# A change to a kernel

A Trainium2 kernel in Tile for eight cores. Each change is traced through the code before it is run; then its result is given, and at the end why.

## The reference

~~~python
import numpy as np
import jax
import jax.numpy as jnp
def _softmax(x, axis=-1):
    return jax.nn.softmax(x, axis=axis)
def _gelu(x):
    return jax.nn.gelu(x, approximate=True)
def _silu(x):
    return jax.nn.silu(x)
def _sigmoid(x):
    return jax.nn.sigmoid(x)
def _layernorm(x, axis=-1, eps=1e-5):
    m = jnp.mean(x, axis=axis, keepdims=True)
    v = jnp.var(x, axis=axis, keepdims=True)
    return (x - m) / jnp.sqrt(v + eps)
def _scatter_add(tgt, idx, src, axis=0):
    return tgt.at[idx].add(src)
def _segment_sum(src, seg, n):
    return jax.ops.segment_sum(src, seg, n)
kernel_name = 'mk_adj_resnorm_d2_adj_64_15752b'
def setup_float32(seed: int = 0):
    np.random.seed(seed)
    _w = jnp.asarray
    def _rec_inputs():
        import jax
        import jax.numpy as jnp
        _gk = jax.random.key(0)
        x = -0.0005207 + 1.001 * jax.random.normal(jax.random.fold_in(_gk, 1), (16, 1024, 64), jnp.float32)
        _w = (1.0 + jnp.arange(1024, dtype=jnp.float32)) ** -0.5
        _w = _w / _w.mean()
        _pij = jnp.clip(0.015625 * _w[:, None] * _w[None, :], 0.0, 1.0)
        _a = jax.random.uniform(jax.random.fold_in(_gk, 2), (1024, 1024)) < _pij
        _a = jnp.logical_or(_a, jnp.swapaxes(_a, -1, -2))
        _a = jnp.logical_or(_a, jnp.eye(1024, dtype=bool))
        _af = _a.astype(jnp.float32)
        _af = _af * jax.random.uniform(jax.random.fold_in(_gk, 3), (1024, 1024), jnp.float32, 0.05, 1)
        adj = _af
        return x, adj
    x, adj = _rec_inputs()
    def _L0_gnn_setup():
        import jax, jax.numpy as jnp
        import numpy as np
        B, N, C_IN, C_OUT = (16, 2048, 64, 64)
        key = jax.random.key(0)
        ks = jax.random.split(key, 7)
        scale = 1.0 / np.sqrt(C_IN)
        return {'x': jax.random.normal(ks[0], (B, N, C_IN), dtype=jnp.float32), 'adj': jax.random.uniform(ks[1], (N, N), dtype=jnp.float32), 'Wq': jax.random.normal(ks[2], (C_OUT, C_IN), dtype=jnp.float32) * scale, 'bq': jax.random.normal(ks[3], (C_OUT,), dtype=jnp.float32) * scale, 'Wk': jax.random.normal(ks[4], (C_OUT, C_IN), dtype=jnp.float32) * scale, 'bk': jax.random.normal(ks[5], (C_OUT,), dtype=jnp.float32) * scale, 'Wv': jax.random.normal(ks[6], (C_OUT, C_IN), dtype=jnp.float32) * scale}
    _L0_gnn_all = _L0_gnn_setup()
    _L0_gnn_in = {k: v for k, v in _L0_gnn_all.items() if k in ('Wq', 'bq', 'Wk', 'bk', 'Wv', )}
    del _L0_gnn_all
    def _L1_gnn_setup():
        import jax, jax.numpy as jnp
        import numpy as np
        B, N, IN_SIZE, K, OUT = (32, 2048, 64, 2, 64)
        NUM_MATRICES = 2 * K + 1
        key = jax.random.key(0)
        k1, k2, k3, k4 = jax.random.split(key, 4)
        inputs_and_state = jax.random.normal(k1, (B, N, IN_SIZE), dtype=jnp.float32)
        support0 = jax.random.uniform(k2, (N, N), dtype=jnp.float32) / N
        support1 = jax.random.uniform(k3, (N, N), dtype=jnp.float32) / N
        fan_in, fan_out = (IN_SIZE * NUM_MATRICES, OUT)
        std = 1.414 * np.sqrt(2.0 / (fan_in + fan_out))
        weight = jax.random.normal(k4, (fan_in, fan_out), dtype=jnp.float32) * std
        bias = jnp.zeros((OUT,), dtype=jnp.float32)
        return {'inputs_and_state': inputs_and_state, 'support0': support0, 'support1': support1, 'weight': weight, 'bias': bias}
    _L1_gnn_all = _L1_gnn_setup()
    _L1_gnn_in = {k: v for k, v in _L1_gnn_all.items() if k in ('weight', 'bias', )}
    del _L1_gnn_all
    return {
        "x": x,
        "adj": adj,
        "L0_gnn_Wq": _L0_gnn_in["Wq"],
        "L0_gnn_bq": _L0_gnn_in["bq"],
        "L0_gnn_Wk": _L0_gnn_in["Wk"],
        "L0_gnn_bk": _L0_gnn_in["bk"],
        "L0_gnn_Wv": _L0_gnn_in["Wv"],
        "L1_gnn_weight": _L1_gnn_in["weight"],
        "L1_gnn_bias": _L1_gnn_in["bias"],
    }
def reference_float32(x, adj, L0_gnn_Wq, L0_gnn_bq, L0_gnn_Wk, L0_gnn_bk, L0_gnn_Wv, L1_gnn_weight, L1_gnn_bias):
    import jax
    import jax.numpy as jnp
    def _L0_gnn_ref(x, adj, Wq, bq, Wk, bk, Wv):
        import jax, jax.numpy as jnp
        import numpy as np
        B, N, C_IN, C_OUT = (16, 2048, 64, 64)
        Q = jnp.einsum('bnc,oc->bno', x, Wq) + bq
        K = jnp.einsum('bnc,oc->bno', x, Wk) + bk
        V = jnp.einsum('bnc,oc->bno', x, Wv)
        score = jnp.einsum('bnc,bmc->bnm', Q, K)
        score = jax.nn.softmax(score, axis=1)
        score = jnp.einsum('bnm,mc->bnc', score, adj)
        out = jnp.einsum('bnm,bmc->bnc', score, V)
        return out
    def _L1_gnn_ref(inputs_and_state, support0, support1, weight, bias):
        import jax, jax.numpy as jnp
        import numpy as np
        B, N, IN_SIZE, K, OUT = (32, 2048, 64, 2, 64)
        NUM_MATRICES = 2 * K + 1
        x0 = inputs_and_state
        x_stack = [x0]
        for support in (support0, support1):
            x1 = jnp.einsum('ij,bjk->bik', support, x0)
            x_stack.append(x1)
            x_prev, x_curr = (x0, x1)
            for _ in range(2, K + 1):
                x2 = 2.0 * jnp.einsum('ij,bjk->bik', support, x_curr) - x_prev
                x_stack.append(x2)
                x_prev, x_curr = (x_curr, x2)
        x_cat = jnp.concatenate(x_stack, axis=-1)
        out = jnp.einsum('bnf,fo->bno', x_cat, weight) + bias
        return out
    x = _layernorm(x + _L0_gnn_ref(x, adj, L0_gnn_Wq, L0_gnn_bq, L0_gnn_Wk, L0_gnn_bk, L0_gnn_Wv), axis=-1)
    x = _layernorm(x + _L1_gnn_ref(x, adj, adj, L1_gnn_weight, L1_gnn_bias), axis=-1)
    return x
def setup_inputs():
    return {k: jnp.asarray(v).astype(jnp.bfloat16) for k, v in setup_float32(0).items()}
def reference(**inputs):
    out = reference_float32(**{k: v.astype(jnp.float32) for k, v in inputs.items()})
    return jax.tree.map(lambda v: v.astype(jnp.bfloat16), out)
~~~

## The kernel

This version passes the check below.

~~~python
from concourse import mybir
import concourse.bass as bass
from concourse.masks import make_identity
F32 = mybir.dt.float32
BF = mybir.dt.bfloat16
ACT = mybir.ActivationFunctionType
ALU = mybir.AluOpType
AX = mybir.AxisListType
def input_shard_spec():
    return {"x": (("core_a", "core_b", "hbm"), None, None)}
def kernel(tc, ins, outs):
    nc = tc.nc
    E = mybir.EngineType
    with (
        tc.tile_pool(name="const", bufs=1) as cp,
        tc.tile_pool(name="data", bufs=1) as dp,
        tc.tile_pool(name="small", bufs=2) as sp,
        tc.tile_pool(name="psS", bufs=2, space=bass.MemoryType.PSUM) as psS,
        tc.tile_pool(name="psA", bufs=1, space=bass.MemoryType.PSUM) as psA,
        tc.tile_pool(name="psM", bufs=3, space=bass.MemoryType.PSUM) as psM,
    ):
        adjT = dp.tile([128, 8, 8, 128], BF, name="adjT")
        every = [dp.tile([128, 8, 512], BF, name=f"every{b}") for b in range(2)]
        with (
            tc.collective(replica_groups=[list(range(8))], shared_outs=[adjT[:], every[0][:], every[1][:]], sems=3) as cc,
            tc.manual_schedule(engines={E.PE, E.DVE, E.Activation}),
        ):
            body(tc, ins, outs, cc, cp, dp, sp, psS, psA, psM, adjT, every)
def body(tc, ins, outs, cc, cp, dp, sp, psS, psA, psM, adjT, every):
    nc = tc.nc
    x, adj = ins["x"], ins["adj"]
    wq, wk, bk, wv = (ins["L0_gnn_" + k] for k in ("Wq", "Wk", "bk", "Wv"))
    w1, b1 = ins["L1_gnn_weight"], ins["L1_gnn_bias"]
    out = outs[0]
    ident = cp.tile([128, 128], BF, name="ident")
    make_identity(nc, ident[:])
    x_sb = dp.tile([128, 2, 8, 64], BF, name="x_sb")
    wqk = cp.tile([64, 3, 64], BF, name="wqk")
    bk_sb = cp.tile([64, 1], BF, name="bk_sb")
    w1_sb = cp.tile([128, 5, 64], BF, name="w1_sb")
    bias_bc = cp.tile([128, 64], BF, name="bias_bc")
    adj_sb = dp.tile([128, 1024], BF, name="adj_sb")
    xv = x.rearrange("b (p t) c -> p b t c", t=8)
    nc.sync.dma_start(out=x_sb[:, 0], in_=xv[:, 0])
    nc.scalar.dma_start(out=wqk[:, 0, :], in_=wq[:, :])
    nc.scalar.dma_start(out=wqk[:, 1, :], in_=wk[:, :])
    nc.sync.dma_start(out=bk_sb[:, 0:1], in_=bk[:].rearrange("(p f) -> p f", f=1))
    pid = nc.sync.partition_id()
    nc.sync.dma_start(out=adj_sb[:], in_=adj.rearrange("(p t) m -> p t m", t=8)[:, bass.ds(pid, 1), :].rearrange("p t m -> p (t m)"))
    nc.sync.dma_start(out=wqk[:, 2, :], in_=wv[:, :])
    nc.sync.dma_start(out=x_sb[:, 1], in_=xv[:, 1])
    nc.scalar.preload_act_table_set("natural_log_exp_and_others")
    w1v = w1.rearrange("(k c) o -> c k o", c=64)
    nc.gpsimd.dma_start(out=w1_sb[0:64], in_=w1v)
    nc.gpsimd.dma_start(out=w1_sb[64:128], in_=w1v)
    nc.gpsimd.dma_start(out=bias_bc[:], in_=b1[:].rearrange("(f c) -> f c", f=1).broadcast_to([128, 64]))
    cen = cp.tile([128, 128], BF, name="cen")
    nc.vector.memset(cen[:], 0.0)
    nc.vector.memset(cen[0:64, 0:64], -1.0 / 64)
    nc.vector.memset(cen[64:128, 64:128], -1.0 / 64)
    onesblk = cp.tile([128, 2], BF, name="onesblk")
    nc.vector.memset(onesblk[:], 0.0)
    nc.vector.memset(onesblk[0:64, 0:1], 1.0 / 64)
    nc.vector.memset(onesblk[64:128, 1:2], 1.0 / 64)
    eps = cp.tile([128, 1], F32, name="eps")
    nc.vector.memset(eps[:], 1e-5)
    wvblk = cp.tile([128, 128], BF, name="wvblk")
    nc.vector.memset(wvblk[:], 0.0)
    w3blk = cp.tile([128, 3, 128], BF, name="w3blk")
    nc.vector.memset(w3blk[:], 0.0)
    nc.vector.tensor_add(cen[:], cen[:], ident[:])
    at = cp.tile([128, 128], BF, name="at")
    dvec = cp.tile([128, 1], F32, name="dvec")
    xt = [dp.tile([128, 512], BF, name=f"xt{b}") for b in range(2)]
    gt = [dp.tile([128, 1024], BF, name=f"gt{b}") for b in range(2)]
    v_sb = dp.tile([128, 8, 2, 64], BF, name="v_sb")
    negm = cp.tile([128, 2, 8], F32, name="negm")
    ssum = cp.tile([128, 2, 8], F32, name="ssum")
    rsum = cp.tile([128, 2, 8], F32, name="rsum")
    Ex = dp.tile([128, 2, 8, 1024], BF, name="Ex")
    us = dp.tile([128, 2, 8, 64], BF, name="us")
    u1 = dp.tile([128, 8, 64], F32, name="u1")
    def transpose_x(b):
        pst = psM.tile([128, 4, 128], BF, name="mm")
        for i in range(4):
            nc.tensor.transpose(pst[:, i, :], x_sb[:, b, 2 * i : 2 * i + 2, :].rearrange("p h c -> p (h c)"), ident[:])
        nc.vector.tensor_copy(xt[b][:], pst[:].rearrange("a t p -> a (t p)"))
    def g_proj(b):
        for h in range(2):
            psg = psM.tile([128, 512], F32, name="mm")
            nc.tensor.matmul(psg[:], lhsT=at[64 * h : 64 * h + 64, :], rhs=xt[b][64 * h : 64 * h + 64, :], start=True, stop=True)
            if h == 0 and b == 0:
                nc.vector.tensor_scalar(gt[b][:, 0:512], psg[:], dvec[:, 0:1], None, op0=ALU.add)
            else:
                nc.scalar.activation(gt[b][:, 512 * h : 512 * h + 512], psg[:], ACT.Identity, bias=dvec[:, 0:1])
    def v_proj(b):
        psv = psM.tile([128, 8, 64], F32, name="mm")
        for i in range(4):
            nc.tensor.matmul(psv[:, 2 * i : 2 * i + 2], lhsT=xt[b][:, 128 * i : 128 * i + 128], rhs=wvblk[:], start=True, stop=True, skip_group_check=True)
        nc.scalar.copy(v_sb[:, :, b], psv[:])
    S = {}
    def s_mm(b, t):
        S[b, t] = ps = psS.tile([128, 1024], F32, name="S")
        col = 512 * (t % 2) + 128 * (t // 2)
        for h in range(2):
            hs = slice(64 * h, 64 * h + 64)
            nc.tensor.matmul(ps[:, 512 * h : 512 * h + 512], lhsT=gt[b][hs, col : col + 128], rhs=xt[b][hs, :], start=True, stop=True)
    def s_max(b, t):
        nc.vector.tensor_reduce(negm[:, b, t : t + 1], S[b, t][:], axis=AX.X, op=ALU.max, negate=True)
    def s_exp(b, t):
        nc.scalar.activation(Ex[:, b, t, :], S[b, t][:], ACT.Exp, bias=negm[:, b, t : t + 1], accum_out=ssum[:, b, t : t + 1])
    def score(b, t):
        s_mm(b, t)
        s_max(b, t)
        s_exp(b, t)
    transpose_x(0)
    psw = psM.tile([128, 512], F32, name="mm")
    for h in range(2):
        hs = slice(64 * h, 64 * h + 64)
        nc.tensor.matmul(psw[hs, 0:128], lhsT=wqk[:, 1], rhs=wqk[:, 0].unsqueeze(1).broadcast_to([64, 2, 64]), start=True, stop=True, skip_group_check=True)
    nc.scalar.copy(at[:], psw[:, 0:128])
    for h in range(2):
        hs = slice(64 * h, 64 * h + 64)
        nc.tensor.matmul(psw[hs, 192:193], lhsT=wqk[:, 0], rhs=bk_sb[:], start=True, stop=True, skip_group_check=True)
    nc.vector.tensor_copy(dvec[:], psw[:, 192:193])
    g_proj(0)
    s_mm(0, 0)
    s_max(0, 0)
    s_exp(0, 0)
    s_mm(0, 1)
    pt = psM.tile([128, 8, 128], BF, name="mm")
    for tm in range(8):
        nc.tensor.transpose(pt[:, tm, :], adj_sb[:, tm::8], ident[:])
    slot = dp.tile([128, 1024], BF, name="slot")
    nc.vector.tensor_copy(slot[:], pt[:].rearrange("m t n -> m (t n)"))
    inc = cc.remote_dma_broadcast_einops(adjT[:].rearrange("m r t n -> m r (t n)"), slot[:], remote_sem=cc.sems[0], repeat="R p f -> S p R f")
    cc.wait_inc(cc.sems[0], inc, acquire=[adjT[:]])
    s_max(0, 1)
    s_exp(0, 1)
    score(0, 2)
    transpose_x(1)
    score(0, 3)
    psw2 = psM.tile([128, 512], F32, name="mm")
    for h in range(2):
        hs = slice(64 * h, 64 * h + 64)
        nc.tensor.matmul(psw2[hs, 0:64], lhsT=wqk[:, 2], rhs=cen[0:64, 0:64], start=True, stop=True, skip_group_check=True)
        nc.vector.tensor_copy(wvblk[hs, hs], psw2[hs, 0:64])
    g_proj(1)
    score(0, 4)
    v_proj(0)
    v_proj(1)
    score(0, 5)
    w3 = cp.tile([128, 3, 64], F32, name="w3")
    w24 = cp.tile([128, 64], F32, name="w24")
    nc.gpsimd.tensor_add(w24[:], w1_sb[:, 2], w1_sb[:, 4])
    nc.gpsimd.tensor_add(w3[:, 0], w24[:], w24[:])
    nc.gpsimd.tensor_add(w3[:, 1], w1_sb[:, 1], w1_sb[:, 3])
    nc.gpsimd.tensor_sub(w3[:, 2], w1_sb[:, 0], w24[:])
    for h in range(2):
        hs = slice(64 * h, 64 * h + 64)
        nc.gpsimd.tensor_add(w3[hs, 2], w3[hs, 2], ident[hs, hs])
    w3m = cp.tile([128, 4], F32, name="w3m")
    nc.vector.tensor_reduce(w3m[:, 0:3], w3[:], axis=AX.X, op=ALU.add)
    nc.vector.tensor_reduce(w3m[:, 3:4], bias_bc[:], axis=AX.X, op=ALU.add)
    nc.vector.tensor_scalar_mul(w3m[:], w3m[:], 1.0 / 64)
    for k in range(3):
        for h in range(2):
            hs = slice(64 * h, 64 * h + 64)
            nc.gpsimd.tensor_scalar(w3blk[hs, k, hs], w3[hs, k], w3m[hs, k : k + 1], None, op0=ALU.subtract)
    bias_c = cp.tile([128, 64], F32, name="bias_c")
    nc.gpsimd.tensor_scalar(bias_c[:], bias_bc[:], w3m[:, 3:4], None, op0=ALU.subtract)
    ob = [dp.tile([128, 8, 64], BF, name=f"o{b}") for b in range(2)]
    acc = [None, None]
    def u_proj(half):
        pu = psM.tile([128, 4, 2, 64], F32, name="mm")
        for k in range(4):
            for tm in range(8):
                nc.tensor.matmul(pu[:, k], lhsT=adjT[:, 4 * half + k, tm, :], rhs=v_sb[:, tm], start=tm == 0, stop=tm == 7, skip_group_check=True)
        ts = slice(4 * half, 4 * half + 4)
        nc.vector.tensor_tensor(us[:, 0, ts], pu[:, :, 0], rsum[:, 0, ts].unsqueeze(2).broadcast_to([128, 4, 64]), op=ALU.mult)
        nc.scalar.copy(u1[:, ts], pu[:, :, 1])
    def attend_mm(b, t):
        if t == 0:
            acc[b] = psA.tile([128, 512], F32, name="acc")
            nc.tensor.matmul(acc[b][:], lhsT=cen[:], rhs=xt[b][:], start=True, stop=False, skip_group_check=True)
        for h in range(2):
            nc.tensor.matmul(acc[b][64 * h : 64 * h + 64, :], lhsT=us[:, b, t], rhs=Ex[:, b, t, 512 * h : 512 * h + 512], start=False, stop=t == 7, skip_group_check=True)
    def tail(b):
        a = acc[b]
        yc = sp.tile([128, 512], BF, name="yc")
        sq = sp.tile([128, 512], BF, name="sq")
        nc.vector.tensor_copy(yc[:], a[:])
        nc.scalar.activation(sq[:], a[:], ACT.Square)
        yield
        psv = psM.tile([128, 8], F32, name="mm")
        for i in range(4):
            nc.tensor.matmul(psv[:, 2 * i : 2 * i + 2], lhsT=sq[:, 128 * i : 128 * i + 128], rhs=onesblk[:], start=True, stop=True, skip_group_check=True)
        lnv = sp.tile([128, 8], F32, name="lnv")
        rstd = sp.tile([128, 8], F32, name="rstd")
        nc.scalar.activation(lnv[:], psv[:], ACT.Ln, bias=eps[:, 0:1])
        nc.scalar.activation(rstd[:], lnv[:], ACT.Exp, scale=-0.5)
        rb = rstd[:].unsqueeze(2).broadcast_to([128, 8, 64])
        zs = []
        for k in range(3):
            pz = psM.tile([128, 8, 64], F32, name="mm")
            for i in range(4):
                nc.tensor.matmul(pz[:, 2 * i : 2 * i + 2], lhsT=yc[:, 128 * i : 128 * i + 128], rhs=w3blk[:, k], start=True, stop=True, skip_group_check=True)
            z = sp.tile([128, 8, 64], BF if k == 0 else F32, name=f"z{k}")
            nc.vector.tensor_tensor(z[:], pz[:], rb, op=ALU.mult)
            zs.append(z)
            yield
        z2, z1, z0f = zs
        z0 = sp.tile([128, 8, 64], BF, name="z0b")
        nc.gpsimd.tensor_tensor(z0[:], z0f[:], bias_c[:].unsqueeze(1).broadcast_to([128, 8, 64]), op=ALU.add)
        a_sb = sp.tile([128, 8, 64], BF, name="a_sb")
        for g in range(2):
            pa = psM.tile([128, 4, 64], F32, name="mm")
            for k in range(4):
                for tm in range(8):
                    nc.tensor.matmul(pa[:, k], lhsT=adjT[:, 4 * g + k, tm, :], rhs=z2[:, tm], start=tm == 0, stop=tm == 7, skip_group_check=True)
            nc.vector.tensor_tensor(a_sb[:, 4 * g : 4 * g + 4], pa[:], z1[:, 4 * g : 4 * g + 4], op=ALU.add)
            yield
        for g in range(2):
            py = psM.tile([128, 4, 64], F32, name="mm")
            nc.tensor.matmul(py[:], lhsT=ident[:], rhs=z0[:, 4 * g : 4 * g + 4], start=True, stop=False, skip_group_check=True)
            for k in range(4):
                for tm in range(8):
                    nc.tensor.matmul(py[:, k], lhsT=adjT[:, 4 * g + k, tm, :], rhs=a_sb[:, tm], start=False, stop=tm == 7, skip_group_check=True)
            sq2 = sp.tile([128, 4, 64], F32, name="sq2")
            nc.scalar.activation(sq2[:], py[:], ACT.Square)
            ss = sp.tile([128, 4], F32, name="ss")
            nc.vector.tensor_reduce(ss[:], sq2[:], axis=AX.X, op=ALU.add)
            ln2 = sp.tile([128, 4], F32, name="ln2")
            rs2 = sp.tile([128, 4], F32, name="rs2")
            nc.scalar.activation(ln2[:], ss[:], ACT.Ln, bias=eps[:, 0:1], scale=1.0 / 64)
            nc.scalar.activation(rs2[:], ln2[:], ACT.Exp, scale=-0.5)
            nc.vector.tensor_tensor(ob[b][:, 4 * g : 4 * g + 4], py[:], rs2[:].unsqueeze(2).broadcast_to([128, 4, 64]), op=ALU.mult)
            send(b, g)
            yield
    ov = out.rearrange("(r b) (p t) c -> b p r (t c)", b=2, t=8)
    def send(b, g):
        if g == 0:
            return
        inc = cc.remote_dma_broadcast_einops(every[b][:], ob[b][:].rearrange("p t c -> p (t c)"), remote_sem=cc.sems[1 + b], repeat="R p f -> S p R f")
        cc.wait_inc(cc.sems[1 + b], inc, acquire=[every[b][:]])
    score(0, 6)
    score(0, 7)
    score(1, 0)
    nc.vector.reciprocal(rsum[:, 0], ssum[:, 0])
    score(1, 1)
    u_proj(0)
    score(1, 2)
    u_proj(1)
    for t in range(4):
        attend_mm(0, t)
    score(1, 3)
    for t in range(4, 8):
        attend_mm(0, t)
    t0 = tail(0)
    next(t0)
    score(1, 4)
    next(t0)
    next(t0)
    score(1, 5)
    next(t0)
    next(t0)
    score(1, 6)
    next(t0)
    next(t0)
    score(1, 7)
    for t in range(7):
        if t % 2 == 0:
            nc.vector.reciprocal(rsum[:, 1, t : t + 2], ssum[:, 1, t : t + 2]) if t < 6 else nc.vector.reciprocal(rsum[:, 1, 6:7], ssum[:, 1, 6:7])
        nc.gpsimd.tensor_scalar(us[:, 1, t], u1[:, t], rsum[:, 1, t : t + 1], None, op0=ALU.mult)
        attend_mm(1, t)
    nc.vector.reciprocal(rsum[:, 1, 7:8], ssum[:, 1, 7:8])
    nc.vector.tensor_scalar(us[:, 1, 7], u1[:, 7], rsum[:, 1, 7:8], None, op0=ALU.mult)
    attend_mm(1, 7)
    for _ in t0:
        pass
    for _ in tail(1):
        pass
    for b in range(2):
        nc.sync.dma_start(out=ov[b][:, 0:4], in_=every[b][:, 0:4])
        nc.scalar.dma_start(out=ov[b][:, 4:8], in_=every[b][:, 4:8])
~~~

## The check

Each version is built for the chip and then run in the instruction-level simulator with its race detector on. The run must end, and the outputs must be finite and agree with the reference within bounds. A version can fail by a data race, a semaphore race, a deadlock, NaN or inf, wrong values, a read of memory that it has not written, or a refusal by the build. The simulator fills memory that was never written with NaN and refuses most reads of bytes that still belong to an earlier tile. Tile gives a tile its slot at its first write; tiles of one tag take their slots in the order in which the code first writes them, while other ready work may be reordered; a deadlock over slots is found when the kernel is built. The race detector takes semaphore waits and drains, with what follows from them, as order. Queue order serves between TensorE's matmuls and transposes, except in the row-tile case below; on another engine it does not order a compute instruction's write after an earlier compute instruction's read, whatever the distance. It also counts as data races, when nothing orders them, two engines on one PSUM bank and 32-partition quadrant, reads included; two matmuls from different row tiles of one tiling mode into one bank and quadrant; and two Pool instructions in which different Q7 cores both read or both write the same 16 partitions, the cores being counted from each operand's start partition. A wait on an engine's compute instruction covers its earlier compute instructions. Most reads of SBUF or PSUM bytes last written under another tensor's name are refused, padding included.

## Change 1, to the kernel above

~~~diff
--- before.py
+++ after.py
@@ -15,9 +15,8 @@
         tc.tile_pool(name="const", bufs=1) as cp,
         tc.tile_pool(name="data", bufs=1) as dp,
         tc.tile_pool(name="small", bufs=2) as sp,
-        tc.tile_pool(name="psS", bufs=2, space=bass.MemoryType.PSUM) as psS,
-        tc.tile_pool(name="psA", bufs=1, space=bass.MemoryType.PSUM) as psA,
-        tc.tile_pool(name="psM", bufs=3, space=bass.MemoryType.PSUM) as psM,
+        tc.tile_pool(name="psS", bufs=3, space=bass.MemoryType.PSUM) as psS,
+        tc.tile_pool(name="psM", bufs=1, space=bass.MemoryType.PSUM) as psM,
     ):
         adjT = dp.tile([128, 8, 8, 128], BF, name="adjT")
         every = [dp.tile([128, 8, 512], BF, name=f"every{b}") for b in range(2)]
@@ -25,8 +24,8 @@
             tc.collective(replica_groups=[list(range(8))], shared_outs=[adjT[:], every[0][:], every[1][:]], sems=3) as cc,
             tc.manual_schedule(engines={E.PE, E.DVE, E.Activation}),
         ):
-            body(tc, ins, outs, cc, cp, dp, sp, psS, psA, psM, adjT, every)
-def body(tc, ins, outs, cc, cp, dp, sp, psS, psA, psM, adjT, every):
+            body(tc, ins, outs, cc, cp, dp, sp, psS, psM, adjT, every)
+def body(tc, ins, outs, cc, cp, dp, sp, psS, psM, adjT, every):
     nc = tc.nc
     x, adj = ins["x"], ins["adj"]
     wq, wk, bk, wv = (ins["L0_gnn_" + k] for k in ("Wq", "Wk", "bk", "Wv"))
@@ -44,11 +43,11 @@
     nc.sync.dma_start(out=x_sb[:, 0], in_=xv[:, 0])
     nc.scalar.dma_start(out=wqk[:, 0, :], in_=wq[:, :])
     nc.scalar.dma_start(out=wqk[:, 1, :], in_=wk[:, :])
-    nc.sync.dma_start(out=bk_sb[:, 0:1], in_=bk[:].rearrange("(p f) -> p f", f=1))
+    nc.scalar.dma_start(out=bk_sb[:, 0:1], in_=bk[:].rearrange("(p f) -> p f", f=1))
     pid = nc.sync.partition_id()
     nc.sync.dma_start(out=adj_sb[:], in_=adj.rearrange("(p t) m -> p t m", t=8)[:, bass.ds(pid, 1), :].rearrange("p t m -> p (t m)"))
+    nc.sync.dma_start(out=x_sb[:, 1], in_=xv[:, 1])
     nc.sync.dma_start(out=wqk[:, 2, :], in_=wv[:, :])
-    nc.sync.dma_start(out=x_sb[:, 1], in_=xv[:, 1])
     nc.scalar.preload_act_table_set("natural_log_exp_and_others")
     w1v = w1.rearrange("(k c) o -> c k o", c=64)
     nc.gpsimd.dma_start(out=w1_sb[0:64], in_=w1v)
@@ -58,6 +57,10 @@
     nc.vector.memset(cen[:], 0.0)
     nc.vector.memset(cen[0:64, 0:64], -1.0 / 64)
     nc.vector.memset(cen[64:128, 64:128], -1.0 / 64)
+    ones2 = cp.tile([128, 128], BF, name="ones2")
+    nc.vector.memset(ones2[:], 0.0)
+    nc.vector.memset(ones2[0:64, 0:64], 1.0 / 64)
+    nc.vector.memset(ones2[64:128, 64:128], 1.0 / 64)
     onesblk = cp.tile([128, 2], BF, name="onesblk")
     nc.vector.memset(onesblk[:], 0.0)
     nc.vector.memset(onesblk[0:64, 0:1], 1.0 / 64)
@@ -74,82 +77,73 @@
     xt = [dp.tile([128, 512], BF, name=f"xt{b}") for b in range(2)]
     gt = [dp.tile([128, 1024], BF, name=f"gt{b}") for b in range(2)]
     v_sb = dp.tile([128, 8, 2, 64], BF, name="v_sb")
-    negm = cp.tile([128, 2, 8], F32, name="negm")
-    ssum = cp.tile([128, 2, 8], F32, name="ssum")
-    rsum = cp.tile([128, 2, 8], F32, name="rsum")
-    Ex = dp.tile([128, 2, 8, 1024], BF, name="Ex")
-    us = dp.tile([128, 2, 8, 64], BF, name="us")
+    negm = cp.tile([128, 16], F32, name="negm")
+    ssum = cp.tile([128, 16], F32, name="ssum")
+    rsum = cp.tile([128, 16], F32, name="rsum")
+    Ex = dp.tile([128, 16, 1024], BF, name="Ex")
+    us = dp.tile([128, 16, 64], BF, name="us")
     u1 = dp.tile([128, 8, 64], F32, name="u1")
-    def transpose_x(b):
-        pst = psM.tile([128, 4, 128], BF, name="mm")
+    slot = dp.tile([128, 1024], BF, name="slot")
+    P = {}
+    def bank(tag, dtype=F32, shape=(128, 512)):
+        return psM.tile(list(shape), dtype, name=tag)
+    def transpose_x(b, tag):
+        pst = P["xt"] = bank(tag, BF, (128, 4, 128))
         for i in range(4):
             nc.tensor.transpose(pst[:, i, :], x_sb[:, b, 2 * i : 2 * i + 2, :].rearrange("p h c -> p (h c)"), ident[:])
-        nc.vector.tensor_copy(xt[b][:], pst[:].rearrange("a t p -> a (t p)"))
-    def g_proj(b):
-        for h in range(2):
-            psg = psM.tile([128, 512], F32, name="mm")
-            nc.tensor.matmul(psg[:], lhsT=at[64 * h : 64 * h + 64, :], rhs=xt[b][64 * h : 64 * h + 64, :], start=True, stop=True)
-            if h == 0 and b == 0:
-                nc.vector.tensor_scalar(gt[b][:, 0:512], psg[:], dvec[:, 0:1], None, op0=ALU.add)
-            else:
-                nc.scalar.activation(gt[b][:, 512 * h : 512 * h + 512], psg[:], ACT.Identity, bias=dvec[:, 0:1])
-    def v_proj(b):
-        psv = psM.tile([128, 8, 64], F32, name="mm")
+    def xt_out(b):
+        nc.vector.tensor_copy(xt[b][:], P["xt"][:].rearrange("a t p -> a (t p)"))
+    def g_mm(b, h, psg):
+        nc.tensor.matmul(psg, lhsT=at[64 * h : 64 * h + 64, :], rhs=xt[b][64 * h : 64 * h + 64, :], start=True, stop=True)
+    def g_out_act(b, lo, hi, src):
+        nc.scalar.activation(gt[b][:, lo:hi], src, ACT.Identity, bias=dvec[:, 0:1])
+    def g_out_dve(b, lo, hi, src):
+        nc.vector.tensor_scalar(gt[b][:, lo:hi], src, dvec[:, 0:1], None, op0=ALU.add)
+    def v_mm(b, tag):
+        psv = P["v"] = bank(tag)
         for i in range(4):
-            nc.tensor.matmul(psv[:, 2 * i : 2 * i + 2], lhsT=xt[b][:, 128 * i : 128 * i + 128], rhs=wvblk[:], start=True, stop=True, skip_group_check=True)
-        nc.scalar.copy(v_sb[:, :, b], psv[:])
+            nc.tensor.matmul(psv[:, 128 * i : 128 * i + 128], lhsT=xt[b][:, 128 * i : 128 * i + 128], rhs=wvblk[:], start=True, stop=True, skip_group_check=True)
     S = {}
-    def s_mm(b, t):
-        S[b, t] = ps = psS.tile([128, 1024], F32, name="S")
+    def s_mm(k):
+        b, t = divmod(k, 8)
+        S[k] = ps = psS.tile([128, 1024], F32, name="S")
         col = 512 * (t % 2) + 128 * (t // 2)
         for h in range(2):
             hs = slice(64 * h, 64 * h + 64)
             nc.tensor.matmul(ps[:, 512 * h : 512 * h + 512], lhsT=gt[b][hs, col : col + 128], rhs=xt[b][hs, :], start=True, stop=True)
-    def s_max(b, t):
-        nc.vector.tensor_reduce(negm[:, b, t : t + 1], S[b, t][:], axis=AX.X, op=ALU.max, negate=True)
-    def s_exp(b, t):
-        nc.scalar.activation(Ex[:, b, t, :], S[b, t][:], ACT.Exp, bias=negm[:, b, t : t + 1], accum_out=ssum[:, b, t : t + 1])
-    def score(b, t):
-        s_mm(b, t)
-        s_max(b, t)
-        s_exp(b, t)
-    transpose_x(0)
-    psw = psM.tile([128, 512], F32, name="mm")
+    def s_max(k):
+        nc.vector.tensor_reduce(negm[:, k : k + 1], S[k][:], axis=AX.X, op=ALU.max, negate=True)
+    def s_exp(k):
+        nc.scalar.activation(Ex[:, k, :], S[k][:], ACT.Exp, bias=negm[:, k : k + 1], accum_out=ssum[:, k : k + 1])
+    transpose_x(0, "mm")
+    xt_out(0)
+    psw = bank("acc")
     for h in range(2):
         hs = slice(64 * h, 64 * h + 64)
         nc.tensor.matmul(psw[hs, 0:128], lhsT=wqk[:, 1], rhs=wqk[:, 0].unsqueeze(1).broadcast_to([64, 2, 64]), start=True, stop=True, skip_group_check=True)
     nc.scalar.copy(at[:], psw[:, 0:128])
+    psg = psS.tile([128, 1024], F32, name="S")
+    g_mm(0, 0, psg[:, 0:512])
+    g_mm(0, 1, psg[:, 512:1024])
     for h in range(2):
         hs = slice(64 * h, 64 * h + 64)
         nc.tensor.matmul(psw[hs, 192:193], lhsT=wqk[:, 0], rhs=bk_sb[:], start=True, stop=True, skip_group_check=True)
     nc.vector.tensor_copy(dvec[:], psw[:, 192:193])
-    g_proj(0)
-    s_mm(0, 0)
-    s_max(0, 0)
-    s_exp(0, 0)
-    s_mm(0, 1)
-    pt = psM.tile([128, 8, 128], BF, name="mm")
+    g_out_dve(0, 0, 256, psg[:, 0:256])
+    g_out_act(0, 512, 768, psg[:, 512:768])
+    g_out_dve(0, 256, 512, psg[:, 256:512])
+    g_out_act(0, 768, 1024, psg[:, 768:1024])
+    s_mm(0)
+    pt = bank("mm", BF, (128, 8, 128))
     for tm in range(8):
         nc.tensor.transpose(pt[:, tm, :], adj_sb[:, tm::8], ident[:])
-    slot = dp.tile([128, 1024], BF, name="slot")
-    nc.vector.tensor_copy(slot[:], pt[:].rearrange("m t n -> m (t n)"))
+    s_mm(1)
+    nc.scalar.copy(slot[:], pt[:].rearrange("m t n -> m (t n)"))
     inc = cc.remote_dma_broadcast_einops(adjT[:].rearrange("m r t n -> m r (t n)"), slot[:], remote_sem=cc.sems[0], repeat="R p f -> S p R f")
     cc.wait_inc(cc.sems[0], inc, acquire=[adjT[:]])
-    s_max(0, 1)
-    s_exp(0, 1)
-    score(0, 2)
-    transpose_x(1)
-    score(0, 3)
-    psw2 = psM.tile([128, 512], F32, name="mm")
-    for h in range(2):
-        hs = slice(64 * h, 64 * h + 64)
-        nc.tensor.matmul(psw2[hs, 0:64], lhsT=wqk[:, 2], rhs=cen[0:64, 0:64], start=True, stop=True, skip_group_check=True)
-        nc.vector.tensor_copy(wvblk[hs, hs], psw2[hs, 0:64])
-    g_proj(1)
-    score(0, 4)
-    v_proj(0)
-    v_proj(1)
-    score(0, 5)
+    s_max(0)
+    s_exp(0)
+    s_mm(2)
     w3 = cp.tile([128, 3, 64], F32, name="w3")
     w24 = cp.tile([128, 64], F32, name="w24")
     nc.gpsimd.tensor_add(w24[:], w1_sb[:, 2], w1_sb[:, 4])
@@ -160,126 +154,203 @@
         hs = slice(64 * h, 64 * h + 64)
         nc.gpsimd.tensor_add(w3[hs, 2], w3[hs, 2], ident[hs, hs])
     w3m = cp.tile([128, 4], F32, name="w3m")
-    nc.vector.tensor_reduce(w3m[:, 0:3], w3[:], axis=AX.X, op=ALU.add)
-    nc.vector.tensor_reduce(w3m[:, 3:4], bias_bc[:], axis=AX.X, op=ALU.add)
-    nc.vector.tensor_scalar_mul(w3m[:], w3m[:], 1.0 / 64)
-    for k in range(3):
+    bias_c = cp.tile([128, 64], BF, name="bias_c")
+    def w3_means():
+        nc.vector.tensor_reduce(w3m[:, 0:3], w3[:], axis=AX.X, op=ALU.add)
+        nc.vector.tensor_reduce(w3m[:, 3:4], bias_bc[:], axis=AX.X, op=ALU.add)
+        nc.vector.tensor_scalar_mul(w3m[:], w3m[:], 1.0 / 64)
+        for k in range(3):
+            for h in range(2):
+                hs = slice(64 * h, 64 * h + 64)
+                nc.gpsimd.tensor_scalar(w3blk[hs, k, hs], w3[hs, k], w3m[hs, k : k + 1], None, op0=ALU.subtract)
+        nc.gpsimd.tensor_scalar(bias_c[:], bias_bc[:], w3m[:, 3:4], None, op0=ALU.subtract)
+    ob = [dp.tile([128, 8, 64], BF, name=f"o{b}") for b in range(2)]
+    biasb = bias_c[:].unsqueeze(1).broadcast_to([128, 8, 64])
+    def w3_mm(dst, lhs, k, start):
+        for i in range(4):
+            nc.tensor.matmul(dst[:, 128 * i : 128 * i + 128], lhsT=lhs[:, 128 * i : 128 * i + 128], rhs=w3blk[:, k], start=start and i == 0, stop=False, skip_group_check=True)
+    def wv_mm():
+        psw2 = P["wv"] = bank("mm")
         for h in range(2):
             hs = slice(64 * h, 64 * h + 64)
-            nc.gpsimd.tensor_scalar(w3blk[hs, k, hs], w3[hs, k], w3m[hs, k : k + 1], None, op0=ALU.subtract)
-    bias_c = cp.tile([128, 64], F32, name="bias_c")
-    nc.gpsimd.tensor_scalar(bias_c[:], bias_bc[:], w3m[:, 3:4], None, op0=ALU.subtract)
-    ob = [dp.tile([128, 8, 64], BF, name=f"o{b}") for b in range(2)]
-    acc = [None, None]
-    def u_proj(half):
-        pu = psM.tile([128, 4, 2, 64], F32, name="mm")
-        for k in range(4):
+            nc.tensor.matmul(psw2[hs, 0:64], lhsT=wqk[:, 2], rhs=cen[0:64, 0:64], start=True, stop=True, skip_group_check=True)
+    def wv_out():
+        for h in range(2):
+            hs = slice(64 * h, 64 * h + 64)
+            nc.scalar.copy(wvblk[hs, hs], P["wv"][hs, 0:64])
+    def u_mm(q, tag):
+        if q % 2 == 0:
+            P["u"] = bank(tag, F32, (128, 4, 2, 64))
+        for k in range(2):
             for tm in range(8):
-                nc.tensor.matmul(pu[:, k], lhsT=adjT[:, 4 * half + k, tm, :], rhs=v_sb[:, tm], start=tm == 0, stop=tm == 7, skip_group_check=True)
+                nc.tensor.matmul(P["u"][:, 2 * (q % 2) + k], lhsT=adjT[:, 2 * q + k, tm, :], rhs=v_sb[:, tm], start=tm == 0, stop=tm == 7, skip_group_check=True)
+    def u_out_dve(half):
         ts = slice(4 * half, 4 * half + 4)
-        nc.vector.tensor_tensor(us[:, 0, ts], pu[:, :, 0], rsum[:, 0, ts].unsqueeze(2).broadcast_to([128, 4, 64]), op=ALU.mult)
-        nc.scalar.copy(u1[:, ts], pu[:, :, 1])
-    def attend_mm(b, t):
-        if t == 0:
-            acc[b] = psA.tile([128, 512], F32, name="acc")
-            nc.tensor.matmul(acc[b][:], lhsT=cen[:], rhs=xt[b][:], start=True, stop=False, skip_group_check=True)
+        nc.vector.tensor_tensor(us[:, ts], P["u"][:, :, 0], rsum[:, ts].unsqueeze(2).broadcast_to([128, 4, 64]), op=ALU.mult)
+    def u_out_act(half):
+        nc.scalar.copy(u1[:, 4 * half : 4 * half + 4], P["u"][:, :, 1])
+    def res_mm(b, acc):
+        nc.tensor.matmul(acc, lhsT=cen[:], rhs=xt[b][:], start=True, stop=False, skip_group_check=True)
+    def av_mm(k, acc):
         for h in range(2):
-            nc.tensor.matmul(acc[b][64 * h : 64 * h + 64, :], lhsT=us[:, b, t], rhs=Ex[:, b, t, 512 * h : 512 * h + 512], start=False, stop=t == 7, skip_group_check=True)
-    def tail(b):
-        a = acc[b]
-        yc = sp.tile([128, 512], BF, name="yc")
-        sq = sp.tile([128, 512], BF, name="sq")
-        nc.vector.tensor_copy(yc[:], a[:])
-        nc.scalar.activation(sq[:], a[:], ACT.Square)
-        yield
-        psv = psM.tile([128, 8], F32, name="mm")
-        for i in range(4):
-            nc.tensor.matmul(psv[:, 2 * i : 2 * i + 2], lhsT=sq[:, 128 * i : 128 * i + 128], rhs=onesblk[:], start=True, stop=True, skip_group_check=True)
-        lnv = sp.tile([128, 8], F32, name="lnv")
-        rstd = sp.tile([128, 8], F32, name="rstd")
-        nc.scalar.activation(lnv[:], psv[:], ACT.Ln, bias=eps[:, 0:1])
-        nc.scalar.activation(rstd[:], lnv[:], ACT.Exp, scale=-0.5)
-        rb = rstd[:].unsqueeze(2).broadcast_to([128, 8, 64])
-        zs = []
-        for k in range(3):
-            pz = psM.tile([128, 8, 64], F32, name="mm")
-            for i in range(4):
-                nc.tensor.matmul(pz[:, 2 * i : 2 * i + 2], lhsT=yc[:, 128 * i : 128 * i + 128], rhs=w3blk[:, k], start=True, stop=True, skip_group_check=True)
-            z = sp.tile([128, 8, 64], BF if k == 0 else F32, name=f"z{k}")
-            nc.vector.tensor_tensor(z[:], pz[:], rb, op=ALU.mult)
-            zs.append(z)
-            yield
-        z2, z1, z0f = zs
-        z0 = sp.tile([128, 8, 64], BF, name="z0b")
-        nc.gpsimd.tensor_tensor(z0[:], z0f[:], bias_c[:].unsqueeze(1).broadcast_to([128, 8, 64]), op=ALU.add)
-        a_sb = sp.tile([128, 8, 64], BF, name="a_sb")
-        for g in range(2):
-            pa = psM.tile([128, 4, 64], F32, name="mm")
-            for k in range(4):
-                for tm in range(8):
-                    nc.tensor.matmul(pa[:, k], lhsT=adjT[:, 4 * g + k, tm, :], rhs=z2[:, tm], start=tm == 0, stop=tm == 7, skip_group_check=True)
-            nc.vector.tensor_tensor(a_sb[:, 4 * g : 4 * g + 4], pa[:], z1[:, 4 * g : 4 * g + 4], op=ALU.add)
-            yield
-        for g in range(2):
-            py = psM.tile([128, 4, 64], F32, name="mm")
-            nc.tensor.matmul(py[:], lhsT=ident[:], rhs=z0[:, 4 * g : 4 * g + 4], start=True, stop=False, skip_group_check=True)
-            for k in range(4):
-                for tm in range(8):
-                    nc.tensor.matmul(py[:, k], lhsT=adjT[:, 4 * g + k, tm, :], rhs=a_sb[:, tm], start=False, stop=tm == 7, skip_group_check=True)
-            sq2 = sp.tile([128, 4, 64], F32, name="sq2")
-            nc.scalar.activation(sq2[:], py[:], ACT.Square)
-            ss = sp.tile([128, 4], F32, name="ss")
-            nc.vector.tensor_reduce(ss[:], sq2[:], axis=AX.X, op=ALU.add)
-            ln2 = sp.tile([128, 4], F32, name="ln2")
-            rs2 = sp.tile([128, 4], F32, name="rs2")
-            nc.scalar.activation(ln2[:], ss[:], ACT.Ln, bias=eps[:, 0:1], scale=1.0 / 64)
-            nc.scalar.activation(rs2[:], ln2[:], ACT.Exp, scale=-0.5)
-            nc.vector.tensor_tensor(ob[b][:, 4 * g : 4 * g + 4], py[:], rs2[:].unsqueeze(2).broadcast_to([128, 4, 64]), op=ALU.mult)
-            send(b, g)
-            yield
+            nc.tensor.matmul(acc[64 * h : 64 * h + 64, :], lhsT=us[:, k], rhs=Ex[:, k, 512 * h : 512 * h + 512], start=False, stop=k % 8 == 7, skip_group_check=True)
+    def recip(lo, hi):
+        nc.vector.reciprocal(rsum[:, lo:hi], ssum[:, lo:hi])
+    def us_pool(k):
+        nc.gpsimd.tensor_scalar(us[:, k], u1[:, k - 8], rsum[:, k : k + 1], None, op0=ALU.mult)
+    def hop(dst, rhs, tms, tns, start=False):
+        for k, tn in enumerate(tns):
+            for tm in tms:
+                nc.tensor.matmul(dst[:, 64 * tn : 64 * tn + 64], lhsT=adjT[:, tn, tm, :], rhs=rhs[:, tm], start=start and k == 0 and tm == 0, stop=tm == 7, skip_group_check=True)
+    def ln2(b, py, g):
+        gs = slice(4 * g, 4 * g + 4)
+        pv = py.rearrange("p (t c) -> p t c", c=64)[:, gs]
+        sq2 = sp.tile([128, 4, 64], F32, name="sq2")
+        ss = sp.tile([128, 4], F32, name="ss")
+        l2 = sp.tile([128, 4], F32, name="l2")
+        rs2 = sp.tile([128, 4], F32, name="rs2")
+        nc.scalar.activation(sq2[:], pv, ACT.Square)
+        nc.vector.tensor_reduce(ss[:], sq2[:], axis=AX.X, op=ALU.add)
+        nc.scalar.activation(l2[:], ss[:], ACT.Ln, bias=eps[:, 0:1], scale=1.0 / 64)
+        nc.scalar.activation(rs2[:], l2[:], ACT.Exp, scale=-0.5)
+        nc.vector.tensor_tensor(ob[b][:, gs], pv, rs2[:].unsqueeze(2).broadcast_to([128, 4, 64]), op=ALU.mult)
+        send(b, g)
     ov = out.rearrange("(r b) (p t) c -> b p r (t c)", b=2, t=8)
     def send(b, g):
         if g == 0:
             return
         inc = cc.remote_dma_broadcast_einops(every[b][:], ob[b][:].rearrange("p t c -> p (t c)"), remote_sem=cc.sems[1 + b], repeat="R p f -> S p R f")
         cc.wait_inc(cc.sems[1 + b], inc, acquire=[every[b][:]])
-    score(0, 6)
-    score(0, 7)
-    score(1, 0)
-    nc.vector.reciprocal(rsum[:, 0], ssum[:, 0])
-    score(1, 1)
-    u_proj(0)
-    score(1, 2)
-    u_proj(1)
-    for t in range(4):
-        attend_mm(0, t)
-    score(1, 3)
-    for t in range(4, 8):
-        attend_mm(0, t)
-    t0 = tail(0)
-    next(t0)
-    score(1, 4)
-    next(t0)
-    next(t0)
-    score(1, 5)
-    next(t0)
-    next(t0)
-    score(1, 6)
-    next(t0)
-    next(t0)
-    score(1, 7)
-    for t in range(7):
-        if t % 2 == 0:
-            nc.vector.reciprocal(rsum[:, 1, t : t + 2], ssum[:, 1, t : t + 2]) if t < 6 else nc.vector.reciprocal(rsum[:, 1, 6:7], ssum[:, 1, 6:7])
-        nc.gpsimd.tensor_scalar(us[:, 1, t], u1[:, t], rsum[:, 1, t : t + 1], None, op0=ALU.mult)
-        attend_mm(1, t)
-    nc.vector.reciprocal(rsum[:, 1, 7:8], ssum[:, 1, 7:8])
-    nc.vector.tensor_scalar(us[:, 1, 7], u1[:, 7], rsum[:, 1, 7:8], None, op0=ALU.mult)
-    attend_mm(1, 7)
-    for _ in t0:
-        pass
-    for _ in tail(1):
-        pass
+    sq0 = dp.tile([128, 512], BF, name="sq0")
+    lv0 = dp.tile([128, 512], F32, name="lv0")
+    rs0 = dp.tile([128, 512], F32, name="rs0")
+    xn0 = dp.tile([128, 512], BF, name="xn0")
+    z20 = dp.tile([128, 8, 64], BF, name="z20")
+    a0 = dp.tile([128, 8, 64], BF, name="a0")
+    def av0(lo, hi):
+        if lo == 0:
+            P["acc0"] = bank("acc")
+            res_mm(0, P["acc0"][:])
+        for k in range(lo, hi):
+            av_mm(k, P["acc0"])
+    def var0_mm():
+        P["var0"] = bank("mm")
+        nc.tensor.matmul(P["var0"][:], lhsT=ones2[:], rhs=sq0[:], start=True, stop=True)
+    def rstd0_act():
+        nc.scalar.activation(lv0[:], P["var0"][:], ACT.Ln, bias=eps[:, 0:1])
+        nc.scalar.activation(rs0[:], lv0[:], ACT.Exp, scale=-0.5)
+    def z20_mm():
+        P["z20"] = bank("mm")
+        w3_mm(P["z20"], xn0, 0, True)
+    def a0_mm(part):
+        if part == 0:
+            P["a0"] = bank("acc")
+            w3_mm(P["a0"], xn0, 1, True)
+        hop(P["a0"], z20, range(8), range(4 * part, 4 * part + 4))
+    def y0_mm(part):
+        if part == 0:
+            P["y0"] = bank("mm")
+            nc.tensor.matmul(P["y0"][:], lhsT=ident[:], rhs=biasb, start=True, stop=False, skip_group_check=True)
+            w3_mm(P["y0"], xn0, 2, False)
+        hop(P["y0"], a0, range(8), range(4 * part, 4 * part + 4))
+    A0 = lambda: a0[:].rearrange("p t c -> p (t c)")
+    nop = lambda: None
+    fill = {
+        0: (lambda: transpose_x(1, "acc"), nop, lambda: xt_out(1)),
+        1: (wv_mm, wv_out, nop),
+        2: (lambda: (P.__setitem__("g", bank("mm")), g_mm(1, 0, P["g"][:])), lambda: g_out_act(1, 0, 512, P["g"][:]), nop),
+        3: (lambda: (P.__setitem__("g", bank("acc")), g_mm(1, 1, P["g"][:])), lambda: g_out_act(1, 512, 1024, P["g"][:]), nop),
+        4: (lambda: v_mm(0, "mm"), lambda: nc.scalar.copy(v_sb[:, :, 0], P["v"][:].rearrange("p (t c) -> p t c", c=64)), w3_means),
+        5: (lambda: v_mm(1, "acc"), lambda: nc.scalar.copy(v_sb[:, :, 1], P["v"][:].rearrange("p (t c) -> p t c", c=64)), nop),
+        6: (lambda: u_mm(0, "mm"), nop, nop),
+        7: (lambda: u_mm(1, "mm"), nop, nop),
+        8: (lambda: u_mm(2, "acc"), nop, lambda: recip(0, 8)),
+        9: (lambda: u_mm(3, "acc"), lambda: u_out_act(1), lambda: u_out_dve(1)),
+        10: (lambda: av0(0, 4), nop, nop),
+        11: (lambda: av0(4, 8), lambda: nc.scalar.activation(sq0[:], P["acc0"][:], ACT.Square), nop),
+        12: (var0_mm, rstd0_act, lambda: nc.vector.tensor_tensor(xn0[:], P["acc0"][:], rs0[:], op=ALU.mult)),
+        13: (z20_mm, lambda: nc.scalar.copy(z20[:].rearrange("p t c -> p (t c)"), P["z20"][:]), lambda: recip(8, 12)),
+        14: (lambda: a0_mm(0), nop, nop),
+        15: (lambda: a0_mm(1), nop, nop),
+    }
+    for k in range(16):
+        pe, act, dve = fill[k]
+        if k == 8:
+            Pu = P["u"]
+        pe()
+        act()
+        if k == 8:
+            save, P["u"] = P["u"], Pu
+            u_out_act(0)
+        if k + 3 < 16:
+            s_mm(k + 3)
+        if k + 1 < 16:
+            s_max(k + 1)
+        dve()
+        if k == 8:
+            u_out_dve(0)
+            P["u"] = save
+        if k == 13:
+            for j in range(8, 12):
+                us_pool(j)
+        if k + 1 < 16:
+            s_exp(k + 1)
+    nc.vector.tensor_copy(A0(), P["a0"][:])
+    recip(12, 15)
+    for j in range(12, 15):
+        us_pool(j)
+    acc1 = psS.tile([128, 1024], F32, name="S")[:, 0:512]
+    res_mm(1, acc1)
+    for k in range(8, 15):
+        av_mm(k, acc1)
+    recip(15, 16)
+    nc.vector.tensor_scalar(us[:, 15], u1[:, 7], rsum[:, 15:16], None, op0=ALU.mult)
+    av_mm(15, acc1)
+    y0_mm(0)
+    yc = sp.tile([128, 512], BF, name="yc")
+    sq = sp.tile([128, 512], BF, name="sq")
+    nc.vector.tensor_copy(yc[:], acc1)
+    nc.scalar.activation(sq[:], acc1, ACT.Square)
+    zps = psS.tile([128, 1024], F32, name="S")
+    z01 = psS.tile([128, 1024], F32, name="S")
+    psv = zps[:, 512:520]
+    for i in range(4):
+        nc.tensor.matmul(psv[:, 2 * i : 2 * i + 2], lhsT=sq[:, 128 * i : 128 * i + 128], rhs=onesblk[:], start=True, stop=True, skip_group_check=True)
+    w3_mm(zps, yc, 0, True)
+    w3_mm(z01, yc, 1, True)
+    w3_mm(z01[:, 512:1024], yc, 2, True)
+    y0_mm(1)
+    lnv = sp.tile([128, 8], F32, name="lnv")
+    rstd = sp.tile([128, 8], F32, name="rstd")
+    nc.scalar.activation(lnv[:], psv, ACT.Ln, bias=eps[:, 0:1])
+    nc.scalar.activation(rstd[:], lnv[:], ACT.Exp, scale=-0.5)
+    z2 = dp.tile([128, 8, 64], BF, name="z2")
+    z1 = dp.tile([128, 8, 64], F32, name="z1")
+    z0 = dp.tile([128, 8, 64], BF, name="z0")
+    def z_out(dst, src, lo, hi):
+        nc.vector.tensor_tensor(dst[:, lo:hi], src.rearrange("p (t c) -> p t c", c=64)[:, lo:hi], rstd[:, lo:hi].unsqueeze(2).broadcast_to([128, hi - lo, 64]), op=ALU.mult)
+    z_out(z2, zps[:, 0:512], 0, 4)
+    z_out(z2, zps[:, 0:512], 4, 8)
+    pa = bank("acc")
+    hop(pa, z2, range(4), range(8), True)
+    ln2(0, P["y0"][:], 0)
+    z_out(z1, z01[:, 0:512], 0, 8)
+    hop(pa, z2, range(4, 8), range(4))
+    ln2(0, P["y0"][:], 1)
+    z_out(z0, z01[:, 512:1024], 0, 8)
+    a1 = dp.tile([128, 8, 64], BF, name="a1")
+    pav = pa[:].rearrange("p (t c) -> p t c", c=64)
+    nc.vector.tensor_tensor(a1[:, 0:4], pav[:, 0:4], z1[:, 0:4], op=ALU.add)
+    hop(pa, z2, range(4, 8), range(4, 8))
+    nc.vector.tensor_tensor(a1[:, 4:8], pav[:, 4:8], z1[:, 4:8], op=ALU.add)
+    py = psS.tile([128, 1024], F32, name="S")
+    nc.tensor.matmul(py[:, 0:512], lhsT=ident[:], rhs=biasb, start=True, stop=False, skip_group_check=True)
+    nc.tensor.matmul(py[:, 0:512], lhsT=ident[:], rhs=z0[:], start=False, stop=False, skip_group_check=True)
+    hop(py, a1, range(4), range(8))
+    hop(py, a1, range(4, 8), range(4))
+    ln2(1, py[:, 0:512], 0)
+    hop(py, a1, range(4, 8), range(4, 8))
+    ln2(1, py[:, 0:512], 1)
     for b in range(2):
         nc.sync.dma_start(out=ov[b][:, 0:4], in_=every[b][:, 0:4])
-        nc.scalar.dma_start(out=ov[b][:, 4:8], in_=every[b][:, 4:8])
+        (nc.gpsimd if b == 0 else nc.scalar).dma_start(out=ov[b][:, 4:8], in_=every[b][:, 4:8])
~~~

### Trace

1. The diff, hunk by hunk.
 - Pools: `psS` goes to 3 bufs of [128,1024] F32. `psA` is gone. `psM` has bufs=1, now with tags "mm" and "acc".
 - DMAs: `bk_sb` moves to the scalar queue, and `x_sb[:, 1]` goes before `wqk[:, 2]`.
 - Constants: `ones2` is added, a block diagonal of 1/64.
 - Indexing: `negm`, `ssum`, `rsum`, `Ex` and `us` are flattened to 16.
 - Prologue: `psg` takes an "S" tile, and the `slot` copy moves to ScalarE.
 - `w3_means` becomes a function and `bias_c` becomes BF.
 - The main loop of 16 trips runs through `fill`. Batch 0 is normalised in transposed layout (`sq0`, `lv0`, `rs0`, `xn0`).
 - The tail of batch 1 uses "S" tiles `acc1`, `zps`, `z01` and `py`.
 - One output DMA moves to gpsimd.

2. PSUM space. "S" is 4096 B per partition, so 2 banks × 3 = 6. "mm" and "acc" are one bank each (largest tile 128·512 F32 = 2 KiB). The total is 8 of 8, which fits. SBUF gains `lv0`, `rs0` and smaller tiles, about 10 KiB on a sum near 100 KiB.

3. Do the single "mm" and "acc" slots deadlock? PE, DVE and Activation follow program order, so it is enough here that every accessor of the old tile comes earlier in the code than the new tile's first write.
 - "mm": xt(0) is read by `xt_out(0)`, then `pt` by the slot copy, `wv` (k=1) by `wv_out`, and `g` (k=2) by `g_out_act`. Next come `v` (k=4), `u` half 0 (k=6,7), `var0` (k=12), `z20` (k=13) and `y0`. `u` half 0 is read at k=8, before k=12; `z20` is copied at k=13, before `y0_mm(0)`.
 - "acc": `psw` is read by at and dvec, then xt(1) (k=0) by `xt_out(1)` in the same trip, `g` (k=3), `v` (k=5), `u` half 1 (k=8,9), `acc0` (k=10), `a0` (k=14) and `pa`. `acc0` is last read by the `xn0` multiply at k=12. `a0` is copied after the loop, before `pa`.
 Every reader precedes the next writer.

4. The "S" ring. The order is psg, S0, S1, S2, and so on. `s_mm(2)` needs psg released; its four readers come before `s_mm(0)`. In trip k, `s_mm(k + 3)` needs S[k] free. `s_exp(k)` was issued in trip k−1, and for k=0 before the loop. Trip 12 issues S15 after `s_exp(12)` of trip 11. `acc1` then needs S13 and `zps`, `z01` need S14, S15, all read in the loop. `py` needs `acc1`, read by `yc` and `sq`. No cycle arises.

5. The `P["u"]` swap at k=8. `Pu` is the "mm" tile of half 0; `pe()` rebinds `P["u"]` to "acc". `u_out_act(0)` and `u_out_dve(0)` run with `Pu`, then `P["u"] = save`. Trip 9 writes groups 2 and 3 of the "acc" tile because q=3 is odd, then reads it. `recip(0, 8)` runs before `u_out_dve(0)`, and `s_exp(7)` was issued at k=6. All of u half 0 was written at k=6 and k=7.

6. Producers before consumers.
 - `s_mm(8)` comes at k=5; gt[1] is complete after k=3 and xt[1] after k=0. `g_mm(1, 0)` at k=2 follows both.
 - `v_mm(0)` at k=4 needs `wvblk`, written by `wv_out` at k=1.
 - `u_mm(0)` at k=6 needs v_sb, complete at k=5.
 - `w3blk` and `bias_c` are filled at k=4 and first used at k=13 and in `y0_mm(0)`.
 - `recip(8, 12)` at k=13 needs `s_exp(11)`, from k=10. `recip(12, 15)` comes after the loop and `s_exp(14)` at k=13.
 `us[:, 15]` comes from `u1[:, 7]`, written by `u_out_act(1)`.

7. Accumulation flags: does any accumulating write meet stale bits? The Trainium skill says a starting matmul clears the bank's bits on the quadrants written, and later writes overwrite where bits are clear. `w3_mm(P["a0"], xn0, 1, True)` starts only at i=0; i=1..3 overwrite and set bits, then `hop` adds in all 512 columns. `y0` starts with the identity times `biasb` over 512 columns; w3 and hop add. `pa` starts at tn=0, tm=0, and tn=1..7 find clear bits at tm=0. The second half (tm 4..7) adds with no further start. `py` starts once over 512 columns. `zps` keeps psv in its other bank, and z01's halves start separately in two banks. No open group meets a second start.

8. `w3_mm` always has `stop=False`, yet z20, zps and z01 are read. The Trainium skill says `last_mm` has no observable effect and that a synchronised mid-group read is allowed. The calls carry `skip_group_check=True`. `var0_mm`, `g_mm`, `s_mm` and the transposes lack it, but all come before the first unstopped group in their banks.

9. Bank conflicts. psg: DVE reads columns 0–511 (bank 0) and ScalarE 512–1023 (bank 1), so they may overlap in time. DVE reads `pav[:, 0:4]` while PE would next write columns 256–511 of the same bank, and `py` is alike with ScalarE and DVE. Tile serialises two engines on one bank of a tensor, so these waits are generated. Row tiles: `g_mm` for h=0 and h=1 go to different banks, as do the two halves of `s_mm`. psw and wv use one row tile with two column tiles.

10. Same-engine reuse in `sp` (bufs=2): does the third `ln2` call overwrite `l2` unordered after ScalarE's own read? Its `l2` write waits for `ss` from DVE. DVE had earlier executed the first call's multiply, which waited for that call's `rs2`, the reader of `l2`. That chain orders it.

11. Values. `ones2` applied to sq0 gives the mean square per 64-channel half, broadcast to those 64 rows, so `rs0` matches acc0's layout [(h c), i·128+p]. `w3_mm` yields column 128i+64h+o, which is t = 2i+h, the layout that `hop` uses. z20 = xn·W[0], a0 = xn·W[1] + A·z20, y0 = bias + xn·W[2] + A·a0: the old algebra with rstd moved forward. Batch 1 has the bias through `ident` and z0 without it. Rounding xn0 and bias_c to BF is of the size already present in yc.

12. Operand legality and transport. Every VectorE instruction has one PSUM input: xn0 takes acc0 with SBUF rs0, and a1 takes pa with SBUF z1. Pool touches only SBUF. A 3-D broadcast `biasb` against a 2-D output has the same element count, 512. The final gpsimd DMA reads every[0] after the acquire and does not cast. The sends still follow the `ob` writes, since `ln2` with g=1 is the last. Which engine `wait_inc` occupies is not printed; no earlier producer of slot or ob depends on a later wait.

13. Weighing. The riskiest new access is the single-slot "mm"/"acc" rotation with the P["u"] swap at k=8, closed by `save, P["u"] = P["u"], Pu` and readers preceding each new tile. Next is the never-stopped z groups, closed by the flag's lack of effect and `skip_group_check=True`. No fault emerged; the forecast is a pass.

Verdict before the run: it passes the check (chance of passing: 82 in 100).

### Result

The version passed the check.

## Why change 1 passed

A near version gave wrong values:

~~~text
AssertionError: relative error 1.864036e-01 > 2e-2
assert 0.18640359716654917 < 0.02
~~~

From that version to this one:

~~~diff
--- before.py
+++ after.py
@@ -169,5 +169,5 @@
     def w3_mm(dst, lhs, k, start):
         for i in range(4):
-            nc.tensor.matmul(dst[:, 128 * i : 128 * i + 128], lhsT=lhs[:, 128 * i : 128 * i + 128], rhs=w3blk[:, k], start=start, stop=False, skip_group_check=True)
+            nc.tensor.matmul(dst[:, 128 * i : 128 * i + 128], lhsT=lhs[:, 128 * i : 128 * i + 128], rhs=w3blk[:, k], start=start and i == 0, stop=False, skip_group_check=True)
     def wv_mm():
         psw2 = P["wv"] = bank("mm")
@@ -202,5 +202,5 @@
         for k, tn in enumerate(tns):
             for tm in tms:
-                nc.tensor.matmul(dst[:, 64 * tn : 64 * tn + 64], lhsT=adjT[:, tn, tm, :], rhs=rhs[:, tm], start=start and tm == 0, stop=tm == 7, skip_group_check=True)
+                nc.tensor.matmul(dst[:, 64 * tn : 64 * tn + 64], lhsT=adjT[:, tn, tm, :], rhs=rhs[:, tm], start=start and k == 0 and tm == 0, stop=tm == 7, skip_group_check=True)
     def ln2(b, py, g):
         gs = slice(4 * g, 4 * g + 4)
~~~

The change could most easily have broken in the groups that share one PSUM bank: `w3_mm` followed by `hop` in `P["a0"]`, and `pa`, built in two passes. The rule is from the skill page on PSUM: a start clears the `has_written` bits, not the data, of the whole 2 KiB bank on the quadrants written, and a later matmul without start overwrites where the bit is clear. `start=start and i == 0` and `start=start and k == 0 and tm == 0` give each bank one start, so later slices overwrite once and then add.

The near version started at every `i` and every `tn`. In `a0`, the start at i=3 left bits only in columns 384–511. The first `hop` matmul of each tn therefore overwrote the projection in columns 0–383 (tn 0–5), dropping xn·W[1] there. In `pa`, the start at tn=7 left bits only for that tn, so the second pass, `range(4, 8)` of tm, overwrote the tm 0–3 sums of tn 0–6. Both losses are finite, which fits the message's relative error of 1.864036e-01; how much each contributes was not run separately. `z20`, `zps` and `z01` are not accumulated onto afterwards, so they were unharmed either way.

On a chip. No chip run of this version is shown, and a pass in the simulator leaves that open.

The trace in hindsight. The forecast was right. Step 7 decided it: it followed both start flags through `a0`, `y0`, `pa` and `py`, and found a single start in each of these banks.

Step 2 is false in "SBUF gains `lv0`, `rs0` and smaller tiles, about 10 KiB". The new tiles come to 13568 B per partition. The double-buffered `z0`, `z1`, `z2`, `z0b` and `a_sb` that go free 14336 B, and `bias_c` another 128 B, so SBUF shrinks by 896 B.

Step 6 is false in "`g_mm(1, 0)` at k=2 follows both": it follows `xt[1]`, written at k=0, but gt[1] is complete only at k=3, and this matmul feeds its first half. The order that matters still holds, since `s_mm(8)` at k=5 follows both. Step 12's "Every VectorE instruction has one PSUM input" is true only as at most one: the reciprocals and memsets have none.

Step 12 left open which engine `wait_inc` occupies: by default it executes nothing and holds this core's later accesses to the acquired buffers. The pass settles step 8's doubt about the groups that are never stopped.

To carry over. When several matmul groups share a PSUM bank and quadrant and are accumulated onto later, check that only the first matmul issued in that bank and quadrant carries the start, because each further start clears the bits of the sums already there.
